# CIN recommendation tower in raw Bass: ordering of the vmat fold against the PE transposes, reviewed with the whole per-block pipeline

A Trainium2 kernel in raw Bass, reviewed for correctness before it was run.

## The reference

~~~python
import numpy as np
import jax
import jax.numpy as jnp
def _softmax(x, axis=-1):
    return jax.nn.softmax(x, axis=axis)
def _gelu(x):
    return jax.nn.gelu(x, approximate=True)
def _silu(x):
    return jax.nn.silu(x)
def _sigmoid(x):
    return jax.nn.sigmoid(x)
def _layernorm(x, axis=-1, eps=1e-05):
    m = jnp.mean(x, axis=axis, keepdims=True)
    v = jnp.var(x, axis=axis, keepdims=True)
    return (x - m) / jnp.sqrt(v + eps)
def _scatter_add(tgt, idx, src, axis=0):
    return tgt.at[idx].add(src)
def _segment_sum(src, seg, n):
    return jax.ops.segment_sum(src, seg, n)
kernel_name = 'mk_dlrm_tower_d1_rec_r8_6e815f'
def setup_inputs(seed: int=0):
    np.random.seed(seed)
    _w = jnp.asarray
    def _rec_inputs():
        import jax
        import jax.numpy as jnp
        _tk = jax.random.key(seed)
        dense_ctx = jax.random.normal(jax.random.fold_in(_tk, 190), (512, 16), jnp.float32)
        ids = jnp.stack([jax.random.randint(jax.random.fold_in(_tk, 200 + f), (512,), 0, v, jnp.int32) for f, v in enumerate([125000, 125000, 1250, 1250, 1000, 125000, 125000, 1000, 125000, 12500, 12500, 125000, 125000, 1250, 1000, 1000, 1250, 1000, 12500, 1250, 1000, 1250, 12500, 12500, 12500, 12500])], axis=1)
        tbl_0 = 0.05 * jax.random.normal(jax.random.fold_in(_tk, 500 + 0), (125000, 32), jnp.float32)
        tbl_1 = 0.05 * jax.random.normal(jax.random.fold_in(_tk, 500 + 1), (125000, 32), jnp.float32)
        tbl_2 = 0.05 * jax.random.normal(jax.random.fold_in(_tk, 500 + 2), (1250, 32), jnp.float32)
        tbl_3 = 0.05 * jax.random.normal(jax.random.fold_in(_tk, 500 + 3), (1250, 32), jnp.float32)
        tbl_4 = 0.05 * jax.random.normal(jax.random.fold_in(_tk, 500 + 4), (1000, 32), jnp.float32)
        tbl_5 = 0.05 * jax.random.normal(jax.random.fold_in(_tk, 500 + 5), (125000, 32), jnp.float32)
        tbl_6 = 0.05 * jax.random.normal(jax.random.fold_in(_tk, 500 + 6), (125000, 32), jnp.float32)
        tbl_7 = 0.05 * jax.random.normal(jax.random.fold_in(_tk, 500 + 7), (1000, 32), jnp.float32)
        tbl_8 = 0.05 * jax.random.normal(jax.random.fold_in(_tk, 500 + 8), (125000, 32), jnp.float32)
        tbl_9 = 0.05 * jax.random.normal(jax.random.fold_in(_tk, 500 + 9), (12500, 32), jnp.float32)
        tbl_10 = 0.05 * jax.random.normal(jax.random.fold_in(_tk, 500 + 10), (12500, 32), jnp.float32)
        tbl_11 = 0.05 * jax.random.normal(jax.random.fold_in(_tk, 500 + 11), (125000, 32), jnp.float32)
        tbl_12 = 0.05 * jax.random.normal(jax.random.fold_in(_tk, 500 + 12), (125000, 32), jnp.float32)
        tbl_13 = 0.05 * jax.random.normal(jax.random.fold_in(_tk, 500 + 13), (1250, 32), jnp.float32)
        tbl_14 = 0.05 * jax.random.normal(jax.random.fold_in(_tk, 500 + 14), (1000, 32), jnp.float32)
        tbl_15 = 0.05 * jax.random.normal(jax.random.fold_in(_tk, 500 + 15), (1000, 32), jnp.float32)
        tbl_16 = 0.05 * jax.random.normal(jax.random.fold_in(_tk, 500 + 16), (1250, 32), jnp.float32)
        tbl_17 = 0.05 * jax.random.normal(jax.random.fold_in(_tk, 500 + 17), (1000, 32), jnp.float32)
        tbl_18 = 0.05 * jax.random.normal(jax.random.fold_in(_tk, 500 + 18), (12500, 32), jnp.float32)
        tbl_19 = 0.05 * jax.random.normal(jax.random.fold_in(_tk, 500 + 19), (1250, 32), jnp.float32)
        tbl_20 = 0.05 * jax.random.normal(jax.random.fold_in(_tk, 500 + 20), (1000, 32), jnp.float32)
        tbl_21 = 0.05 * jax.random.normal(jax.random.fold_in(_tk, 500 + 21), (1250, 32), jnp.float32)
        tbl_22 = 0.05 * jax.random.normal(jax.random.fold_in(_tk, 500 + 22), (12500, 32), jnp.float32)
        tbl_23 = 0.05 * jax.random.normal(jax.random.fold_in(_tk, 500 + 23), (12500, 32), jnp.float32)
        tbl_24 = 0.05 * jax.random.normal(jax.random.fold_in(_tk, 500 + 24), (12500, 32), jnp.float32)
        tbl_25 = 0.05 * jax.random.normal(jax.random.fold_in(_tk, 500 + 25), (12500, 32), jnp.float32)
        _rk = jax.random.fold_in(_tk, 7)
        W_top1 = 0.0606339 * jax.random.normal(jax.random.fold_in(_tk, 801), (272, 512), jnp.float32)
        W_top2 = 0.0441942 * jax.random.normal(jax.random.fold_in(_tk, 802), (512, 256), jnp.float32)
        W_top3 = 0.0625 * jax.random.normal(jax.random.fold_in(_tk, 803), (256, 1), jnp.float32)
        b_top1 = jnp.zeros((512,), jnp.float32)
        b_top2 = jnp.zeros((256,), jnp.float32)
        return (dense_ctx, ids, tbl_0, tbl_1, tbl_2, tbl_3, tbl_4, tbl_5, tbl_6, tbl_7, tbl_8, tbl_9, tbl_10, tbl_11, tbl_12, tbl_13, tbl_14, tbl_15, tbl_16, tbl_17, tbl_18, tbl_19, tbl_20, tbl_21, tbl_22, tbl_23, tbl_24, tbl_25, W_top1, b_top1, W_top2, b_top2, W_top3)
    dense_ctx, ids, tbl_0, tbl_1, tbl_2, tbl_3, tbl_4, tbl_5, tbl_6, tbl_7, tbl_8, tbl_9, tbl_10, tbl_11, tbl_12, tbl_13, tbl_14, tbl_15, tbl_16, tbl_17, tbl_18, tbl_19, tbl_20, tbl_21, tbl_22, tbl_23, tbl_24, tbl_25, W_top1, b_top1, W_top2, b_top2, W_top3 = _rec_inputs()
    def _L0_rec_setup():
        import jax, jax.numpy as jnp
        import numpy as np
        M_FIELDS = 26
        H1 = 128
        H2 = 128
        BATCH = 256
        EMB_K = 32
        def _cin_layer(x_prev, x0, W, b):
            return jnp.einsum('bik,bjk,hij->bhk', x_prev, x0, W) + b[None, :, None]
        key = jax.random.key(seed)
        k0, k1, k2, k3, k4 = jax.random.split(key, 5)
        inputs = jax.random.normal(k0, (BATCH, M_FIELDS, EMB_K), dtype=jnp.float32)
        W1 = jax.random.normal(k1, (H1, M_FIELDS, M_FIELDS), dtype=jnp.float32) * 0.05
        b1 = jax.random.normal(k2, (H1,), dtype=jnp.float32) * 0.05
        W2 = jax.random.normal(k3, (H2, H1, M_FIELDS), dtype=jnp.float32) * 0.05
        b2 = jax.random.normal(k4, (H2,), dtype=jnp.float32) * 0.05
        return {'inputs': inputs, 'W1': W1, 'b1': b1, 'W2': W2, 'b2': b2}
    _L0_rec_all = _L0_rec_setup()
    _L0_rec_in = {k: v for k, v in _L0_rec_all.items() if k in ('W1', 'b1', 'W2', 'b2')}
    del _L0_rec_all
    return {'dense_ctx': dense_ctx, 'ids': ids, 'tbl_0': tbl_0, 'tbl_1': tbl_1, 'tbl_2': tbl_2, 'tbl_3': tbl_3, 'tbl_4': tbl_4, 'tbl_5': tbl_5, 'tbl_6': tbl_6, 'tbl_7': tbl_7, 'tbl_8': tbl_8, 'tbl_9': tbl_9, 'tbl_10': tbl_10, 'tbl_11': tbl_11, 'tbl_12': tbl_12, 'tbl_13': tbl_13, 'tbl_14': tbl_14, 'tbl_15': tbl_15, 'tbl_16': tbl_16, 'tbl_17': tbl_17, 'tbl_18': tbl_18, 'tbl_19': tbl_19, 'tbl_20': tbl_20, 'tbl_21': tbl_21, 'tbl_22': tbl_22, 'tbl_23': tbl_23, 'tbl_24': tbl_24, 'tbl_25': tbl_25, 'W_top1': W_top1, 'b_top1': b_top1, 'W_top2': W_top2, 'b_top2': b_top2, 'W_top3': W_top3, 'L0_rec_W1': _L0_rec_in['W1'], 'L0_rec_b1': _L0_rec_in['b1'], 'L0_rec_W2': _L0_rec_in['W2'], 'L0_rec_b2': _L0_rec_in['b2']}
def reference(dense_ctx, ids, tbl_0, tbl_1, tbl_2, tbl_3, tbl_4, tbl_5, tbl_6, tbl_7, tbl_8, tbl_9, tbl_10, tbl_11, tbl_12, tbl_13, tbl_14, tbl_15, tbl_16, tbl_17, tbl_18, tbl_19, tbl_20, tbl_21, tbl_22, tbl_23, tbl_24, tbl_25, W_top1, b_top1, W_top2, b_top2, W_top3, L0_rec_W1, L0_rec_b1, L0_rec_W2, L0_rec_b2):
    import jax
    import jax.numpy as jnp
    def _L0_rec_ref(inputs, W1, b1, W2, b2):
        import jax, jax.numpy as jnp
        import numpy as np
        M_FIELDS = 26
        H1 = 128
        H2 = 128
        BATCH = 256
        EMB_K = 32
        def _cin_layer(x_prev, x0, W, b):
            return jnp.einsum('bik,bjk,hij->bhk', x_prev, x0, W) + b[None, :, None]
        x1 = _cin_layer(inputs, inputs, W1, b1)
        x2 = _cin_layer(x1, inputs, W2, b2)
        res = jnp.concatenate([x1, x2], axis=1)
        return jnp.sum(res, axis=-1)
    e = jnp.stack([tbl_0[ids[:, 0]], tbl_1[ids[:, 1]], tbl_2[ids[:, 2]], tbl_3[ids[:, 3]], tbl_4[ids[:, 4]], tbl_5[ids[:, 5]], tbl_6[ids[:, 6]], tbl_7[ids[:, 7]], tbl_8[ids[:, 8]], tbl_9[ids[:, 9]], tbl_10[ids[:, 10]], tbl_11[ids[:, 11]], tbl_12[ids[:, 12]], tbl_13[ids[:, 13]], tbl_14[ids[:, 14]], tbl_15[ids[:, 15]], tbl_16[ids[:, 16]], tbl_17[ids[:, 17]], tbl_18[ids[:, 18]], tbl_19[ids[:, 19]], tbl_20[ids[:, 20]], tbl_21[ids[:, 21]], tbl_22[ids[:, 22]], tbl_23[ids[:, 23]], tbl_24[ids[:, 24]], tbl_25[ids[:, 25]]], axis=1)
    z = _L0_rec_ref(e, L0_rec_W1, L0_rec_b1, L0_rec_W2, L0_rec_b2)
    z = z.reshape(z.shape[0], -1)
    h = jnp.concatenate([z, dense_ctx], axis=1)
    h = jnp.maximum(h @ W_top1 + b_top1, 0.0)
    h = jnp.maximum(h @ W_top2 + b_top2, 0.0)
    y = h @ W_top3
    return y
_drawn_inputs = setup_inputs
def setup_inputs(seed=0):
    import zlib
    import numpy as np
    out = dict(_drawn_inputs(seed))
    spreads = {'b_top1': (0.0, 2.0), 'b_top2': (0.0, 0.8)}
    factors = {'tbl_0': 8.0,
     'tbl_1': 8.0,
     'tbl_2': 8.0,
     'tbl_3': 8.0,
     'tbl_4': 8.0,
     'tbl_5': 8.0,
     'tbl_6': 8.0,
     'tbl_7': 8.0,
     'tbl_8': 8.0,
     'tbl_9': 8.0,
     'tbl_10': 8.0,
     'tbl_11': 8.0,
     'tbl_12': 8.0,
     'tbl_13': 8.0,
     'tbl_14': 8.0,
     'tbl_15': 8.0,
     'tbl_16': 8.0,
     'tbl_17': 8.0,
     'tbl_18': 8.0,
     'tbl_19': 8.0,
     'tbl_20': 8.0,
     'tbl_21': 8.0,
     'tbl_22': 8.0,
     'tbl_23': 8.0,
     'tbl_24': 8.0,
     'tbl_25': 8.0,
     'L0_rec_W1': 8.0,
     'L0_rec_W2': 4.141,
     'dense_ctx': 5.906}
    for name, (base, spread) in spreads.items():
        noise = np.random.default_rng([zlib.crc32(name.encode()), seed]).standard_normal(out[name].shape)
        drawn = base * np.exp(spread * noise) if base else spread * noise
        out[name] = jnp.asarray(drawn.astype(out[name].dtype))
    for name, factor in factors.items():
        out[name] = (out[name] * factor).astype(out[name].dtype)
    return out
~~~

## The kernel before

This version failed with a data race:

~~~text
RaceCondition: Single-core race (core 0)
READ(vmat) without proper synchronization with prior op WRITE(vmat) which is DVE instruction #123, but this READ is only synchronized with DVE instructions through #121.
Prior Instruction I-1530 : DVE TensorTensor out=[dt.float32@vmat_set+2465:[[9152, 128], [352, 7]]] in=[dt.float32@vmat_set+2465:[[9152, 128], [352, 7]], dt.float32@vmat_set+303:[[9152, 128], [1, 7]]] op=AluOpType.add 
Current Instruction I-454 :  PE Matmult out=[dt.float32@bank3_set+128:[[512, 128], [1, 128]]] in=[dt.float32@ident_set:[[128, 128], [1, 128]], dt.float32@vmat_set+2464:[[9152, 128], [1, 128]]] start_tensor_calc=True stop_tensor_calc=True is_transpose=True tile_size=(128, 128) tile_position=(0, 0) 
~~~

~~~python
from contextlib import ExitStack
import concourse.bass as bass
from concourse import mybir
F32 = mybir.dt.float32
I32 = mybir.dt.int32
U32 = mybir.dt.uint32
ALU = mybir.AluOpType
ACT = mybir.ActivationFunctionType
P = 128
SQ = 32
B, F, K, H = 512, 26, 32, 128
NQ = B // P
NG = P // SQ
ND, N1, N2 = 16, 512, 256
M1, M2 = N1 // P, N2 // P
CLIQUES = [(0, 7), (7, 6), (13, 1), (14, 12)]
START = [0]
for _, n in CLIQUES:
    START.append(START[-1] + n * (n + 1) // 2)
LIST1 = START[-1]
C0, C1, C2, C3 = (n for _, n in CLIQUES)
L2 = C0 + C1
NL2 = F - L2
A0 = L2 + C2
XB = LIST1
SB = XB + A0 * C3
RB = SB + C0 * (C1 + C2)
UB = RB + C1 * C2
NCOL = UB + 1
LIST2 = UB - SB
EF = 64
NS = EF + F
NP = P + NS
assert LIST1 == P and LIST2 <= EF and UB == F * (F + 1) // 2
NS1 = (F + 1) * NG
NS2 = (NL2 + 1) * NG
HALF = SQ // 2
G1, G2 = 4, 8
CB = 3
def build(nc, ids, tables, dense_t, w1, w2_t, columns, w_top1, w_top2, y):
    with ExitStack() as ctx:
        def sb(name, shape, dt=F32):
            return ctx.enter_context(nc.sbuf_tensor(name, shape, dt))
        def sem(name):
            return ctx.enter_context(nc.semaphore(name))
        idx = sb("idx", [P, NQ, F], I32)
        emb = sb("emb", [P, 2, F * K])
        emb_t = sb("emb_t", [P, 2, F, SQ])
        prod = sb("prod", [P, SQ, NP])
        diag = sb("diag", [P, SQ, F + 1, NG])
        sums1 = sb("sums1", [P, 2, F + 1, P])
        sums2 = sb("sums2", [NS, 2, NL2 + 1, P])
        cross = sb("cross", [P, CB, P])
        ident = sb("ident", [P, P])
        w1_sb = sb("w1_sb", [P, F, F])
        w2_sb = sb("w2_sb", [P, F, P])
        w1_pairs = sb("w1_pairs", [P, NCOL])
        w1_cross = sb("w1_cross", [P, CB, P])
        vmat = sb("vmat", [P, F, NCOL])
        u_pad = sb("u_pad", [P, NS])
        v1_t = sb("v1_t", [P, F, P])
        v2_t = sb("v2_t", [EF, NL2, P])
        z1w = sb("z1w", [P, 2 + CB, P])
        z2u = sb("z2u", [NS, P])
        cols_sb = sb("cols_sb", [P, 2 + M1 + 2 * M2])
        b12 = cols_sb[:, 0:2]
        bt1 = cols_sb[:, 2:2 + M1]
        bt2 = cols_sb[:, 2 + M1:2 + M1 + M2]
        wt3 = cols_sb[:, 2 + M1 + M2:]
        kbias = sb("kbias", [P, 2])
        wt1 = sb("wt1", [P, 2, N1])
        wt1_d = sb("wt1_d", [ND, N1])
        wt2 = sb("wt2", [P, M1, N2])
        dense = sb("dense", [ND, NQ, P])
        z_sb = sb("z_sb", [P, 2, P])
        h1_sb = sb("h1_sb", [P, M1, P])
        h2_sb = sb("h2_sb", [P, M2, P])
        y_sb = sb("y_sb", [1, B])
        bank = [ctx.enter_context(nc.psum_tensor(f"bank{i}", [P, 512], F32)) for i in range(8)]
        sum1_banks, sum2_banks = bank[0:4], bank[4:6]
        z_bank, mlp_bank = bank[6], bank[7]
        ids_in = sem("ids_in")
        cin_in = sem("cin_in")
        w2_in = sem("w2_in")
        mlp_in = sem("mlp_in")
        gathered = [sem(f"gathered{q}") for q in range(NQ)]
        ident_cleared = sem("ident_cleared")
        ident_made = sem("ident_made")
        cleared = sem("cleared")
        halved = sem("halved")
        pairs_built = sem("pairs_built")
        cross_built = sem("cross_built")
        v_filled = sem("v_filled")
        v_out_act = sem("v_out_act")
        v_out_dve = sem("v_out_dve")
        v_folded = sem("v_folded")
        turned_filled = sem("turned_filled")
        turned_out = sem("turned_out")
        emb_turned = sem("emb_turned")
        prod_ready = sem("prod_ready")
        diag_ready = sem("diag_ready")
        half_used = sem("half_used")
        sum1_filled = sem("sum1_filled")
        sum1_out = sem("sum1_out")
        sum2_filled = sem("sum2_filled")
        sum2_out = sem("sum2_out")
        cross_ready = sem("cross_ready")
        z_filled = sem("z_filled")
        z_ready = sem("z_ready")
        h1_filled = sem("h1_filled")
        h1_ready = sem("h1_ready")
        h2_filled = sem("h2_filled")
        h2_ready = sem("h2_ready")
        y_filled = sem("y_filled")
        y_ready = sem("y_ready")
        stored = sem("stored")
        block = ctx.enter_context(nc.Block())
        turns = [(w1_pairs[:, 0:LIST1], z1w[:, 0, :]), (w1_pairs[:, SB:UB], z1w[0:LIST2, 1, :])]
        turns += [(w1_cross[:, s, :], z1w[:, 2 + s, :]) for s in range(CB)]
        turns += [(u_pad[:, :], z2u[:, :])]
        W1_TURNS = len(turns)
        turns += [(vmat[:, l, 0:LIST1], v1_t[:, l, :]) for l in range(F)]
        turns += [(vmat[:, L2 + l, SB:UB], v2_t[0:LIST2, l, :]) for l in range(NL2)]
        @block.sync
        def _(sp):
            sp.dma_start(idx[:], ids.rearrange("(q p) f -> p q f", p=P)).then_inc(ids_in, 16)
            sp.dma_start(w1_sb[:], w1).then_inc(cin_in, 16)
            sp.dma_start(cols_sb[:], columns).then_inc(cin_in, 16)
            sp.dma_start(w2_sb[:], w2_t).then_inc(w2_in, 16)
            sp.dma_start(wt1[:], w_top1[0:2 * P].rearrange("(c p) n -> p c n", p=P)).then_inc(mlp_in, 16)
            sp.dma_start(wt1_d[:], w_top1[2 * P:]).then_inc(mlp_in, 16)
            sp.dma_start(wt2[:], w_top2.rearrange("(c p) n -> p c n", p=P)).then_inc(mlp_in, 16)
            sp.dma_start(dense[:], dense_t).then_inc(mlp_in, 16)
            sp.wait_ge(y_ready, NQ)
            sp.dma_start(y.rearrange("b o -> o b"), y_sb[:]).then_inc(stored, 16)
            sp.wait_ge(stored, 16)
        @block.gpsimd
        def _(pool):
            nc.gpsimd.memset(ident[:], 0.0).then_inc(ident_cleared, 1)
            pool.wait_ge(ident_cleared, 1)
            nc.gpsimd.affine_select(out=ident[:], in_=ident[:], compare_op=ALU.not_equal, fill=1.0, base=0,
                                    pattern=[[-1, P]], channel_multiplier=1).then_inc(ident_made, 1)
            pool.wait_ge(ids_in, 16)
            for q in range(NQ):
                if q >= 2:
                    pool.wait_ge(emb_turned, q - 1)
                for f in range(F):
                    nc.gpsimd.indirect_dma_start(
                        out=emb[:, q % 2, f * K:(f + 1) * K], out_offset=None, in_=tables[f],
                        in_offset=bass.IndirectOffsetOnAxis(ap=idx[:, q, f:f + 1].bitcast(U32), axis=0),
                    ).then_inc(gathered[q], 16)
        @block.tensor
        def _(pe):
            pe.wait_ge(pairs_built, 1)
            pe.wait_ge(w2_in, 16)
            for l in range(F):
                if l >= 4:
                    pe.wait_ge(v_out_act if l % 2 == 0 else v_out_dve, (l - 4) // 2 + 1)
                nc.tensor.matmul(bank[l % 4][:, 0:NCOL], w2_sb[:, l, :], w1_pairs[:, :],
                                 start=True, stop=True).then_inc(v_filled, 1)
            pe.wait_ge(ident_made, 1)
            pe.wait_ge(cross_built, 1)
            pe.wait_ge(v_folded, 1)
            for n, (src, _) in enumerate(turns):
                if n == W1_TURNS:
                    pe.wait_ge(v_folded, 2)
                if n % 4 == 0 and n >= 16:
                    pe.wait_ge(turned_out, n // 4 - 3)
                rows = src.shape[1]
                mm = nc.tensor.transpose(bank[n // 4 % 4][0:rows, n % 4 * P:(n % 4 + 1) * P], src, ident[:])
                if n % 4 == 3 or n == len(turns) - 1:
                    mm.then_inc(turned_filled, 1)
            pe.wait_ge(turned_out, (len(turns) + 3) // 4)
            for q in range(NQ):
                for t in range(SQ):
                    if t % HALF == 0:
                        pe.wait_ge(prod_ready, 2 * q + t // HALF + 1)
                        pe.wait_ge(diag_ready, 2 * q + t // HALF + 1)
                    n1, n2 = q * (SQ // G1) + t // G1, q * (SQ // G2) + t // G2
                    if t % G1 == 0 and n1 >= 4:
                        pe.wait_ge(sum1_out, n1 - 3)
                    if t % G2 == 0 and n2 >= 2:
                        pe.wait_ge(sum2_out, n2 - 1)
                    moving = diag[:, t].rearrange("p l g -> p (l g)")
                    o1, o2 = t % G1 * NS1, t % G2 * NS2
                    mm = nc.tensor.matmul(sum1_banks[n1 % 4][:, o1:o1 + NS1], prod[:, t, 0:P], moving,
                                          start=True, stop=True)
                    if t % G1 == G1 - 1:
                        mm.then_inc(sum1_filled, 1)
                    mm = nc.tensor.matmul(sum2_banks[n2 % 2][0:NS, o2:o2 + NS2], prod[:, t, P:NP],
                                          moving[:, NG * L2:], start=True, stop=True)
                    if t % G2 == G2 - 1:
                        mm.then_inc(sum2_filled, 1)
                pe.wait_ge(sum1_out, (q + 1) * (SQ // G1))
                pe.wait_ge(sum2_out, (q + 1) * (SQ // G2))
                s = q % 2
                z2, z1 = z_bank[:, 0:P], z_bank[:, P:2 * P]
                for l in range(F):
                    nc.tensor.matmul(z2, v1_t[:, l, :], sums1[:, s, l, :], start=(l == 0), stop=False)
                for l in range(NL2):
                    nc.tensor.matmul(z2, v2_t[0:LIST2, l, :], sums2[0:LIST2, s, l, :], start=False, stop=False)
                nc.tensor.matmul(z2, z2u[:, :], sums2[:, s, NL2, :], start=False, stop=True)
                nc.tensor.matmul(z1, z1w[:, 0, :], sums1[:, s, F, :], start=True, stop=False)
                nc.tensor.matmul(z1, z1w[0:LIST2, 1, :], sums2[0:LIST2, s, NL2, :], start=False, stop=False)
                pe.wait_ge(cross_ready, q + 1)
                for c in range(CB):
                    mm = nc.tensor.matmul(z1, z1w[:, 2 + c, :], cross[:, c, :], start=False, stop=(c == CB - 1))
                mm.then_inc(z_filled, 1)
                if q == 0:
                    pe.wait_ge(mlp_in, 16 * 4)
                pe.wait_ge(z_ready, q + 1)
                if q:
                    pe.wait_ge(y_ready, q)
                for m in range(M1):
                    cols = slice(m * P, (m + 1) * P)
                    nc.tensor.matmul(mlp_bank[:, cols], wt1[:, 0, cols], z_sb[:, 0, :], start=True, stop=False)
                    nc.tensor.matmul(mlp_bank[:, cols], wt1[:, 1, cols], z_sb[:, 1, :], start=False, stop=False)
                    mm = nc.tensor.matmul(mlp_bank[:, cols], wt1_d[:, cols], dense[:, q, :], start=False, stop=True)
                mm.then_inc(h1_filled, 1)
                pe.wait_ge(h1_ready, q + 1)
                for m in range(M2):
                    for c in range(M1):
                        mm = nc.tensor.matmul(z_bank[:, (2 + m) * P:(3 + m) * P], wt2[:, c, m * P:(m + 1) * P],
                                              h1_sb[:, c, :], start=(c == 0), stop=(c == M1 - 1))
                mm.then_inc(h2_filled, 1)
                pe.wait_ge(h2_ready, q + 1)
                for c in range(M2):
                    mm = nc.tensor.matmul(mlp_bank[0:1, 0:P], wt3[:, c:c + 1], h2_sb[:, c, :],
                                          start=(c == 0), stop=(c == M2 - 1))
                mm.then_inc(y_filled, 1)
        @block.scalar
        def _(act):
            for l in range(0, F, 2):
                act.wait_ge(v_filled, l + 1)
                nc.scalar.activation(vmat[:, l, :], bank[l % 4][:, 0:NCOL], ACT.Copy).then_inc(v_out_act, 1)
            for n in range((len(turns) + 3) // 4):
                act.wait_ge(turned_filled, n + 1)
                for i, (src, dst) in enumerate(turns[4 * n:4 * n + 4]):
                    last = nc.scalar.activation(dst, bank[n % 4][0:src.shape[1], i * P:(i + 1) * P], ACT.Copy)
                last.then_inc(turned_out, 1)
            for q in range(NQ):
                act.wait_ge(emb_turned, q + 1)
                if q == 0:
                    act.wait_ge(cleared, 1)
                for half in range(2):
                    if q:
                        act.wait_ge(half_used, 2 * q + half - 1)
                    ts = slice(half * HALF, (half + 1) * HALF)
                    for g in range(NG):
                        rows = slice(g * SQ, (g + 1) * SQ)
                        last = nc.scalar.activation(
                            diag[rows, ts, 0:F, g], emb_t[rows, q % 2, :, ts].rearrange("p f t -> p t f"), ACT.Copy)
                    last.then_inc(diag_ready, 1)
                for n in range(SQ // G1):
                    act.wait_ge(sum1_filled, q * (SQ // G1) + n + 1)
                    if q >= 2 and n == 0:
                        act.wait_ge(z_filled, q - 1)
                    src = sum1_banks[n % 4][:, 0:G1 * NS1].rearrange("p (t l g) -> p l t g", t=G1, g=NG)
                    dst = sums1[:, q % 2, :, n * G1 * NG:(n + 1) * G1 * NG].rearrange("p l (t g) -> p l t g", g=NG)
                    nc.scalar.activation(dst, src, ACT.Copy).then_inc(sum1_out, 1)
                    if n % 2:
                        m = n // 2
                        act.wait_ge(sum2_filled, q * (SQ // G2) + m + 1)
                        src = sum2_banks[m % 2][0:NS, 0:G2 * NS2].rearrange("p (t l g) -> p l t g", t=G2, g=NG)
                        dst = sums2[:, q % 2, :, m * G2 * NG:(m + 1) * G2 * NG].rearrange("p l (t g) -> p l t g", g=NG)
                        nc.scalar.activation(dst, src, ACT.Copy).then_inc(sum2_out, 1)
                act.wait_ge(z_filled, q + 1)
                if q == 0:
                    act.wait_ge(cin_in, 32)
                    act.wait_ge(cross_built, 1)
                nc.scalar.activation(z_sb[:, 0, :], z_bank[:, P:2 * P], ACT.Identity, bias=kbias[:, 0:1])
                nc.scalar.activation(z_sb[:, 1, :], z_bank[:, 0:P], ACT.Identity,
                                     bias=kbias[:, 1:2]).then_inc(z_ready, 1)
                if q == 0:
                    act.wait_ge(mlp_in, 16 * 4)
                act.wait_ge(h1_filled, q + 1)
                for m in range(M1):
                    last = nc.scalar.activation(h1_sb[:, m, :], mlp_bank[:, m * P:(m + 1) * P], ACT.Relu,
                                                bias=bt1[:, m:m + 1])
                last.then_inc(h1_ready, 1)
                act.wait_ge(h2_filled, q + 1)
                for m in range(M2):
                    last = nc.scalar.activation(h2_sb[:, m, :], z_bank[:, (2 + m) * P:(3 + m) * P], ACT.Relu,
                                                bias=bt2[:, m:m + 1])
                last.then_inc(h2_ready, 1)
                act.wait_ge(y_filled, q + 1)
                nc.scalar.activation(y_sb[:, q * P:(q + 1) * P].rearrange("o (g t) -> o t g", g=NG),
                                     mlp_bank[0:1, 0:P].rearrange("o (t g) -> o t g", g=NG),
                                     ACT.Copy).then_inc(y_ready, 1)
        @block.vector
        def _(dve):
            nc.vector.memset(diag[:], 0.0)
            nc.vector.memset(prod[:, :, P + LIST2:P + EF], 0.0)
            nc.vector.memset(cross[:], 0.0)
            nc.vector.memset(w1_cross[:], 0.0)
            nc.vector.memset(u_pad[:], 0.0).then_inc(cleared, 1)
            dve.wait_ge(cleared, 1)
            for g in range(NG):
                last = nc.vector.memset(diag[g * SQ:(g + 1) * SQ, :, F, g], 1.0)
            last.then_inc(cleared, 1)
            dve.wait_ge(cin_in, 32)
            eye = w1_sb[:].rearrange("p a b -> p (a b)")[:, 0:F * F:F + 1]
            nc.vector.tensor_scalar(eye, eye, 0.5, None, ALU.mult).then_inc(halved, 1)
            dve.wait_ge(halved, 1)
            for c, (f0, n) in enumerate(CLIQUES):
                for j in range(n):
                    o = START[c] + j * (j + 1) // 2
                    nc.vector.tensor_tensor(w1_pairs[:, o:o + j + 1], w1_sb[:, f0:f0 + j + 1, f0 + j],
                                            w1_sb[:, f0 + j, f0:f0 + j + 1], ALU.add)
            for o, u0, nu, v0, nv in ((XB, 0, A0, A0, C3), (SB, 0, C0, C0, C1 + C2), (RB, C0, C1, L2, C2)):
                nc.vector.tensor_tensor(
                    w1_pairs[:, o:o + nu * nv].rearrange("p (u v) -> p u v", v=nv),
                    w1_sb[:, u0:u0 + nu, v0:v0 + nv],
                    w1_sb[:, v0:v0 + nv, u0:u0 + nu].rearrange("p v u -> p u v"), ALU.add)
            nc.vector.tensor_copy(w1_pairs[:, UB:NCOL], cols_sb[:, 0:1]).then_inc(pairs_built, 1)
            nc.vector.tensor_scalar(kbias[:], b12, float(K), None, ALU.mult)
            dve.wait_ge(pairs_built, 1)
            for a in range(C3):
                last = nc.vector.tensor_copy(w1_cross[:, a % CB, a // CB * SQ:a // CB * SQ + A0],
                                             w1_pairs[:, XB + a:SB:C3])
            last.then_inc(cross_built, 1)
            for l in range(1, F, 2):
                dve.wait_ge(v_filled, l + 1)
                nc.vector.tensor_copy(vmat[:, l, :], bank[l % 4][:, 0:NCOL]).then_inc(v_out_dve, 1)
            dve.wait_ge(v_out_act, F // 2)
            dve.wait_ge(v_out_dve, F // 2)
            x = vmat[:, :, XB:SB].rearrange("p l (u a) -> p l u a", a=C3)
            s_ = vmat[:, :, SB:RB].rearrange("p l (u v) -> p l u v", v=C1 + C2)
            r = vmat[:, :, RB:UB]
            nc.vector.tensor_copy(u_pad[:, EF:NS], vmat[:, :, UB]).then_inc(v_folded, 1)
            def add(dst, term):
                return nc.vector.tensor_tensor(dst, dst, term, ALU.add)
            for second in range(2):
                for c, (f0, n) in enumerate(CLIQUES):
                    for j in range(n):
                        m = j if second else j + 1
                        if m == 0:
                            continue
                        o = START[c] + j * (j + 1) // 2
                        def term(pairs):
                            if second:
                                return pairs[:, f0:f0 + m, j, :].rearrange("p i v -> p v i")
                            return pairs[:, f0 + j, 0:m, :].rearrange("p i v -> p v i")
                        if c == 3:
                            t3 = x[:, f0:f0 + m, :, j].rearrange("p i u -> p u i") if second else x[:, f0 + j, :, 0:m]
                            add(vmat[:, 0:A0, o:o + m], t3)
                        else:
                            add(vmat[:, A0:F, o:o + m], term(x[:, :, f0:f0 + n]))
                        if c == 0:
                            add(vmat[:, C0:A0, o:o + m], term(s_))
                        if c == 1:
                            t1 = s_[:, f0:f0 + m, :, j].rearrange("p i u -> p u i") if second else s_[:, f0 + j, :, 0:m]
                            add(vmat[:, 0:C0, o:o + m], t1)
                            t2 = r[:, f0:f0 + m, j] if second else r[:, f0 + j, 0:m]
                            add(vmat[:, L2, o:o + m], t2)
                for v in range(C1 + C2):
                    dst = vmat[:, A0:F, SB + v:RB:C1 + C2]
                    if second:
                        add(dst, x[:, 0:C0, C0 + v, :].rearrange("p u a -> p a u"))
                    else:
                        add(dst, x[:, C0 + v, 0:C0, :].rearrange("p u a -> p a u"))
                dst = vmat[:, A0:F, RB:UB]
                last = add(dst, x[:, C0:L2, L2, :].rearrange("p v a -> p a v") if second
                           else x[:, L2, C0:L2, :].rearrange("p v a -> p a v"))
                dst = s_[:, L2, :, 0:C1]
                last = add(dst, r[:, 0:C0, :] if second
                           else s_[:, C0:L2, :, C1].rearrange("p v u -> p u v"))
                last.then_inc(v_folded, 1)
                if not second:
                    dve.wait_ge(v_folded, 2)
            for q in range(NQ):
                dve.wait_ge(gathered[q], 16 * F)
                if q >= 2:
                    dve.wait_ge(diag_ready, 2 * q - 2)
                et = emb_t[:, q % 2]
                nc.vector.transpose(et.rearrange("p f t -> p (f t)"), emb[:, q % 2]).then_inc(emb_turned, 1)
                dve.wait_ge(emb_turned, q + 1)
                for half in range(2):
                    if q:
                        dve.wait_ge(half_used, 2 * q + half - 1)
                    ts = slice(half * HALF, (half + 1) * HALF)
                    def fields(a, n):
                        return et[:, a:a + n, ts].rearrange("p f t -> p t f")
                    for c, (f0, n) in enumerate(CLIQUES):
                        for j in range(n):
                            o = START[c] + j * (j + 1) // 2
                            nc.vector.tensor_tensor(prod[:, ts, o:o + j + 1], fields(f0, j + 1),
                                                    fields(f0 + j, 1).to_broadcast([P, HALF, j + 1]), ALU.mult)
                    o = P
                    for v in range(C0):
                        nv = C1 + C2
                        nc.vector.tensor_tensor(prod[:, ts, o:o + nv], fields(C0, nv),
                                                fields(v, 1).to_broadcast([P, HALF, nv]), ALU.mult)
                        o += nv
                    nc.vector.tensor_tensor(prod[:, ts, o:o + C1], fields(C0, C1),
                                            fields(L2, 1).to_broadcast([P, HALF, C1]), ALU.mult)
                    nc.vector.tensor_copy(prod[:, ts, P + EF:NP], fields(0, F)).then_inc(prod_ready, 1)
                dve.wait_ge(sum2_out, (q + 1) * (SQ // G2))
                if q:
                    dve.wait_ge(z_filled, q)
                for g in range(NG):
                    a = A0 - L2 + CB * g
                    last = nc.vector.tensor_copy(cross[g * SQ:g * SQ + A0, :, :],
                                                 sums2[EF:EF + A0, q % 2, a:a + CB, :])
                last.then_inc(cross_ready, 1)
def kernel(**inputs):
    import numpy as np
    import concourse.bacc as bacc
    from concourse.bass_utils import run_bass_kernel_spmd as run
    nc = bacc.Bacc("TRN2", target_bir_lowering=False, num_devices=1)
    arrays = {}
    def give(name, a):
        a = np.ascontiguousarray(a)
        arrays["in_" + name] = a
        return nc.dram_tensor("in_" + name, a.shape, mybir.dt.from_np(a.dtype), kind="ExternalInput").ap()
    ids = give("ids", inputs["ids"])
    tables = [give(f"tbl_{f}", inputs[f"tbl_{f}"]) for f in range(F)]
    dense_t = give("dense_t", np.asarray(inputs["dense_ctx"]).reshape(NQ, NG, SQ, ND).transpose(3, 0, 2, 1)
                   .reshape(ND, NQ, P))
    w1 = give("w1", inputs["L0_rec_W1"])
    w2_t = give("w2_t", np.asarray(inputs["L0_rec_W2"]).transpose(1, 2, 0))
    vectors = [np.asarray(inputs[n]).reshape(-1, P) for n in ("L0_rec_b1", "L0_rec_b2", "b_top1", "b_top2", "W_top3")]
    columns = give("columns", np.concatenate(vectors).T)
    y = nc.dram_tensor("out_y", (B, 1), F32, kind="ExternalOutput").ap()
    build(nc, ids, tables, dense_t, w1, w2_t, columns, give("W_top1", inputs["W_top1"]),
          give("W_top2", inputs["W_top2"]), y)
    r = run(nc, [arrays], core_ids=[0])
    return r.results[0]["out_y"]
~~~

## The change

The kernel gathers 26 embeddings for each of 512 rows and forms the pairwise field products needed for two CIN layers. It contracts the products against a block-diagonal copy of the embeddings and finishes with a three-layer MLP, working in four blocks of 128 rows. The weights are prepared once: W1 and W2 are combined into `vmat`, equivalent triples are folded together by DVE in two passes, and PE transposes the result. The change makes the PE transposes of `vmat` start only after both fold passes, by waiting for the third increment of `v_folded`.

~~~diff
--- before.py
+++ after.py
@@ -162,9 +162,9 @@
             pe.wait_ge(cross_built, 1)
             pe.wait_ge(v_folded, 1)
             for n, (src, _) in enumerate(turns):
                 if n == W1_TURNS:
-                    pe.wait_ge(v_folded, 2)
+                    pe.wait_ge(v_folded, 3)
                 if n % 4 == 0 and n >= 16:
                     pe.wait_ge(turned_out, n // 4 - 3)
                 rows = src.shape[1]
                 mm = nc.tensor.transpose(bank[n // 4 % 4][0:rows, n % 4 * P:(n % 4 + 1) * P], src, ident[:])
~~~

## The check

The check is the build for the chip, then a run in the instruction-level simulator with its race detector on. The run must end, and the outputs must be finite and agree with the reference within bounds. The ways it can end:

A. it passes
B. a data race: two accesses to the same memory (SBUF, PSUM or DRAM) that nothing orders, a PSUM bank conflict among them
C. a semaphore race: a wait that different increments can meet, or an increment or clear that is not ordered with a wait and can change what the wait sees
D. deadlock or hang: instructions wait on each other for ever, whether the build finds the cycle, the simulator stops, or the run times out
E. NaN or inf turns up in an output or on the way
F. wrong values: finite, but they differ from the reference by more than the check allows
G. a read of memory that was never written or still holds another tile's data, or an access out of bounds
H. the build refuses the kernel: no space, an operand or instruction that the hardware rules do not allow, or a check of the builder such as low-precision accumulation
I. the chip stops the program with an error

## The review, before the run

**The changed wait.** `v_folded` is raised by the `u_pad` copy (1), by the last add of pass one (2) and by the last add of pass two (3). The reported race was a pass-two add, `vmat[:, 7:14, 1:2]`, against the transpose of `vmat[:, 7, 0:128]`. `pe.wait_ge(v_folded, 3)` now covers every DVE add. DVE itself waits only for 2, so no cycle arises here. The ACT copies into `vmat` are covered because DVE waited `v_out_act` 13 first.

**The fold itself.** The `x` columns are never written. The `s_` and `r` reads use l of 0 to 12, while writes to those columns use l of 13 and up. Pass two rewrites pass-one results only after `dve.wait_ge(v_folded, 2)`. Safe.

**Transposes.** There are 6 + 26 + 13 = 45 turns, so 12 groups. `turned_filled` gets 11 + 1 increments, and ACT gives 12 `turned_out`. Group g reuses bank g % 4 after `turned_out` ≥ g − 3. Safe.

**Block q = 0.**
- `emb` is read after `gathered[0]` ≥ 416, which is 26 × 16. `emb_t` is read after `emb_turned` 1.
- `prod` is fully written: columns 0–127, 128–182, zeros in 183–191, fields in 192–217.
- `diag` is cleared, its ones are set, and ACT fills it. PE waits for both `prod_ready` and `diag_ready`.
- sum1 uses 4 × 108 = 432 columns and sum2 uses 8 × 56 = 448, each within a bank. Reuse is gated by `sum1_out` ≥ n1 − 3 and `sum2_out` ≥ n2 − 1.
- In `z_bank`, the z2 group closes before z1 starts, so the clear of the written-bits costs nothing. `z_ready`, `h1_ready` and `h2_ready` separate ACT reads from later PE writes.
- `cross` is copied after `sum2_out` 4 and read after `cross_ready` 1. Slice a = 3g + c agrees with `w1_cross`.
- `kbias` is ordered by `cross_built`, and `cols_sb` by `cin_in` 32.

Block 0 should finish, with `y_ready` at 1. No race or unwritten read was found on that path.

**Block q = 1, the least trusted place: `half_used`.** It guards reuse of `prod` and `diag`, which have no second buffer. ACT and DVE both run `wait_ge(half_used, 2 * q + half - 1)` under `if q:`. The value asked for is right if PE raises it once per half: 1 and 2 at q = 1, up to 6 at q = 3.

Looking for the increment, the PE loop raises `sum1_filled`, `sum2_filled`, `z_filled`, `h1_filled`, `h2_filled` and `y_filled`. The name `half_used` occurs only in its `sem("half_used")` line and in the two waits. No `then_inc(half_used, 1)` exists on any engine, so it stays at 0.

With NQ = 4, the engines stop as follows:
- DVE transposes block 1 (`emb_turned` = 2), then waits for `half_used` ≥ 1 for ever.
- ACT ends block 0, passes `emb_turned` ≥ 2, then waits for `half_used` ≥ 1 for ever.
- PE at q = 1, t = 0 waits for `prod_ready` ≥ 3, which stands at 2.
- Pool finishes its gathers, since it needs `emb_turned` of at most 2.
- SP waits for `y_ready` ≥ 4, which stands at 1.

This is the unsatisfiable semaphore wait that the Trainium skill's page "Debugging Trainium Hangs" names among the causes of kernel-level hangs. The earlier version stopped on its race during weight preparation, before any engine could reach this wait.

**Other suspicions.** The build is unchanged apart from one wait value, and the earlier version already reached simulation, so a refusal is unlikely. Multi-DMA semaphores (`cin_in`, `mlp_in`, `gathered`) are waited on only at their totals. Values cannot be compared if the run does not end. An undiscovered race in block 0 is the main alternative.

Chances: A 1%, B 5%, C 1%, D 90%, E 1%, F 1%, G 0.5%, H 0.3%, I 0.2%.

Forecast: D.

## The result

The version deadlocked.

~~~text
DeadlockException: Deadlock detected!
simulate(): machine quiescent with 29 timeline(s) still parked — deadlock:
  core 0 I-1242: parked on SemWait { wait: SyncWait { sync_type: semaphore, id: 123, ant_name: Some("half_used"), wait_mode: sem_ge_imm, wait_value: Some(1), wait_reg: None }, receive_overhead_ns: 8 }
  core 0 I-1243: parked on DeviceAcquire { device: Engine { engine: Activation, component: WAIT_STAGE }, role: OTHER, parts: DeviceParts { mask: 65535, mode: 0 } }
  core 0 I-1244: parked on DeviceAcquire { device: Engine { engine: Activation, component: WAIT_STAGE }, role: OTHER, parts: DeviceParts { mask: 65535, mode: 0 } }
  core 0 I-1245: parked on DeviceAcquire { device: Engine { engine: Activation, component: WAIT_STAGE }, role: OTHER, parts: DeviceParts { mask: 65535, mode: 0 } }
  core 0 I-1247: parked on DeviceAcquire { device: Engine { engine: Activation, component: WAIT_STAGE }, role: OTHER, parts: DeviceParts { mask: 65535, mode: 0 } }
  core 0 I-1248: parked on DeviceAcquire { device: Engine { engine: Activation, component: WAIT_STAGE }, role: OTHER, parts: DeviceParts { mask: 65535, mode: 0 } }
  core 0 I-1249: parked on DeviceAcquire { device: Engine { engine: Activation, component: WAIT_STAGE }, role: OTHER, parts: DeviceParts { mask: 65535, mode: 0 } }
  core 0 I-1250: parked on DeviceAcquire { device: Engine { engine: Activation, component: WAIT_STAGE }, role: OTHER, parts: DeviceParts { mask: 65535, mode: 0 } }
  core 0 I-1252: parked on DeviceAcquire { device: Engine { engine: Activation, component: WAIT_STAGE }, role: OTHER, parts: DeviceParts { mask: 65535, mode: 0 } }
  core 0 I-1260: parked on DeviceAcquire { device: Engine { engine: Activation, component: ISSUE_QUEUE }, role: OTHER, parts: DeviceParts { mask: 65535, mode: 0 } }
  core 0 I-1658: parked on SemWait { wait: SyncWait { sync_type: semaphore, id: 123, ant_name: Some("half_used"), wait_mode: sem_ge_imm, wait_value: Some(1), wait_reg: None }, receive_overhead_ns: 7 }
  core 0 I-1659: parked on DeviceAcquire { device: Engine { engine: DVE, component: WAIT_STAGE }, role: OTHER, parts: DeviceParts { mask: 65535, mode: 0 } }
  core 0 I-1660: parked on DeviceAcquire { device: Engine { engine: DVE, component: WAIT_STAGE }, role: OTHER, parts: DeviceParts { mask: 65535, mode: 0 } }
  core 0 I-1661: parked on DeviceAcquire { device: Engine { engine: DVE, component: WAIT_STAGE }, role: OTHER, parts: DeviceParts { mask: 65535, mode: 0 } }
  core 0 I-1662: parked on DeviceAcquire { de
~~~

## The repair

A later version passed the same check. Against the failing version:

~~~diff
--- before.py
+++ after.py
@@ -99,7 +99,6 @@
         emb_turned = sem("emb_turned")
         prod_ready = sem("prod_ready")
         diag_ready = sem("diag_ready")
-        half_used = sem("half_used")
         sum1_filled = sem("sum1_filled")
         sum1_out = sem("sum1_out")
         sum2_filled = sem("sum2_filled")
@@ -121,6 +120,8 @@
         W1_TURNS = len(turns)
         turns += [(vmat[:, l, 0:LIST1], v1_t[:, l, :]) for l in range(F)]
         turns += [(vmat[:, L2 + l, SB:UB], v2_t[0:LIST2, l, :]) for l in range(NL2)]
+        def half_used(q, half):
+            return q * (SQ // G2) + (half + 1) * (HALF // G2)
         @block.sync
         def _(sp):
             sp.dma_start(idx[:], ids.rearrange("(q p) f -> p q f", p=P)).then_inc(ids_in, 16)
@@ -244,7 +245,7 @@
                     act.wait_ge(cleared, 1)
                 for half in range(2):
                     if q:
-                        act.wait_ge(half_used, 2 * q + half - 1)
+                        act.wait_ge(sum2_filled, half_used(q - 1, half))
                     ts = slice(half * HALF, (half + 1) * HALF)
                     for g in range(NG):
                         rows = slice(g * SQ, (g + 1) * SQ)
@@ -377,7 +378,7 @@
                 dve.wait_ge(emb_turned, q + 1)
                 for half in range(2):
                     if q:
-                        dve.wait_ge(half_used, 2 * q + half - 1)
+                        dve.wait_ge(sum2_filled, half_used(q - 1, half))
                     ts = slice(half * HALF, (half + 1) * HALF)
                     def fields(a, n):
                         return et[:, a:a + n, ts].rearrange("p f t -> p t f")
~~~

## Which parts matter

Each of these was run through the same check:

- the repair without its part at lines 102 to 102 (from `half_used = sem("half_used")`) of the failing version: passed the check

## Why

**The fault.** A semaphore is waited on and never raised. `half_used = sem("half_used")` creates it, and ACT and DVE both run `wait_ge(half_used, 2 * q + half - 1)` under `if q:`. No `then_inc` in the kernel names it, so it stays at 0. The guard skips block 0, so the first value asked for is 2 × 1 + 0 − 1 = 1, at q = 1, half 0. That is the `wait_value: Some(1)` printed for both I-1242 and I-1658. The entries that follow them are parked on Activation (its wait stage, and for I-1260 its issue queue) and on the wait stage of DVE, so one waiter is on each engine.

**Order of events.**
- DVE copies `cross` for block 0 after `sum2_out` reaches 4. It transposes block 1, which brings `emb_turned` to 2, and stops ahead of the first `prod` write of block 1.
- ACT finishes block 0, with `y_ready` at 1. It passes its `emb_turned` wait for 2 and stops ahead of the first `diag` copy of block 1.
- PE, at q = 1 and t = 0, comes to `pe.wait_ge(prod_ready, 2 * q + t // HALF + 1)`, which asks for 3 where `prod_ready` stands at 2. That wait precedes every matmul of block 1.
- SP waits for `y_ready` 4.

PE is held by DVE and ACT, and SP by ACT. DVE and ACT are held by nobody: no later line on any engine would release them. This is a missing producer and not a cycle. The PE and SP states follow from the code, because the printed message is cut off before any such line.

**The edit under review.** `pe.wait_ge(v_folded, 3)` did not cause this. The two waits were already in the earlier version. Both lie behind block 0's matmuls, and PE issues those only after the transposes where the `vmat` race was reported. Raising its value let the run get past that race and reach block 1. The line stays in the version that passed.

**The repair.** The two waits now read `sum2_filled`, which PE does raise, with the target `q * (SQ // G2) + (half + 1) * (HALF // G2)`, called with q − 1. SQ // G2 is 4 and HALF // G2 is 2. At q = 1 the targets are 2 and 4, and at q = 3 they are 10 and 12. PE raises `sum2_filled` at t = 7, 15, 23 and 31 of each block, so 2 and 4 are reached exactly at the ends of the two halves of block 0.

The increment sits on the second matmul of the trip, after the one that fills sum1. Both matmuls read `prod` and `diag`, and the Trainium skill's "TensorE: Matmul & The Clock Gate" says matmuls start and end in program order. A count of 2 therefore means that every read of half 0 is over. This cures the fault: the buffers are still guarded before reuse, now by a count that arrives.

The helper function and the two changed waits carry the cure. Deleting the old `sem("half_used")` line has no part in it, since the repair without that deletion passed. No run separates the two waits. With one left on a semaphore that is never raised, its engine should still park at q = 1 (not run). Dropping both waits should end the hang too, without a new race on `prod` or `diag` (not run). Before block q starts, DVE has already waited for `sum2_out` to reach q × 4 and ACT for `sum2_filled` to reach q × 4, so both are already behind PE's reads of the block before, and the repaired waits are met when they are reached.

The evidence does not settle whether raising `half_used` itself on PE would also pass. The instruction that ends each half already carries the `sum2_filled` increment.

## On a chip

It would hang on a chip too: ACT and DVE would wait for a count that no instruction produces, and the run would end in a timeout. This rests on the code and on the Trainium skill's "Debugging Trainium Hangs", which names unsatisfiable semaphore waits as a cause of kernel-level hangs; no chip run is shown.

## The review in hindsight

The review was right in letter and in cause. The deciding step was to look for the producer of the guard and not stop at its formula: "Looking for the increment, the PE loop raises `sum1_filled`, `sum2_filled`, `z_filled`, `h1_filled`, `h2_filled` and `y_filled`." The formula alone looks sound, and the review says so, since 1 and 2 at q = 1 would be correct if something counted halves.

It also followed block 0 to its end and saw that `if q:` hides the wait until block 1. Its predicted first value, `half_used` ≥ 1 on both DVE and ACT, is the one that the tool printed. It kept the edited line apart from the fault by noting that the earlier version "stopped on its race during weight preparation, before any engine could reach this wait".

## What to carry to other kernels

For each semaphore in hand-synchronised code, list the instructions that raise it as well as the waits, and compare the total raised with the largest value asked for. A wait under `if q:` is first met on the second trip, so trace at least one trip past the guard. When an edit removes an early failure, check the code behind it afresh, since the run that failed early did not reach it. A reuse guard can often take its count from a semaphore that the consumer already raises, if that increment sits on the last read of the buffer; check too that all earlier reads are over when it fires, and whether another wait on the same engine already gives that order.
